# Relative-position attention followed by a routed mixture-of-experts feed-forward

A Trainium2 kernel in raw Bass, and a series of changes to it. Each change is traced through the code, then its result is given.

The attention phase runs 16 iterations of 32 heads each. For every head the tensor engine forms position and content scores in PSUM. The position scores pass through DRAM to be shifted and return into one of eight slots of `shifted`, where the vector engine adds the content scores and the scalar engine takes the exponential. The tensor engine then transposes the probabilities through the two banks of `tp`, the vector and scalar engines copy them into `pt`, and `times_values` multiplies `pt` by `val`. The feed-forward phase loops over eight experts, and during some of those passes it also mixes attention output into `mid` and stores it. Each engine runs its own instruction stream, and counting semaphores such as `t_full`, `t_out_dve`, `added` and `m_stored` order the reuse of buffers between engines.

## The inputs

The reference program's inputs, by name, type and shape:

~~~text
L0_attn_x: float32 [32, 512, 256]
L0_attn_Wq: float32 [256, 256]
L0_attn_bq: float32 [256]
L0_attn_Wk: float32 [256, 256]
L0_attn_bk: float32 [256]
L0_attn_Wv: float32 [256, 256]
L0_attn_bv: float32 [256]
L0_attn_Wp: float32 [256, 256]
L0_attn_bp: float32 [256]
L0_attn_Wo: float32 [256, 256]
L0_attn_bo: float32 [256]
L0_attn_u: float32 [1, 16, 1, 16]
L0_attn_v: float32 [1, 16, 1, 16]
L0_ffn_gate_w: float32 [256, 8]
L0_ffn_w1: float32 [8, 256, 1024]
L0_ffn_w2: float32 [8, 1024, 256]
~~~

## The kernel

This version passes the check below. Parts that the changes do not touch are left out, as marked.

~~~python
from contextlib import ExitStack
import numpy as np
import concourse.bass as bass
from concourse import mybir
ALU = mybir.AluOpType
ACT = mybir.ActivationFunctionType
F32 = mybir.dt.float32
F32R = mybir.dt.float32r
BF16 = mybir.dt.bfloat16
U32 = mybir.dt.uint32
AX_X = mybir.AxisListType.X
P = 128
D = 256
DC = D // P
B = 32
S = 512
TT = S // P
H = 16
HD = D // H
NQ = 4
QH = H // NQ
GH = 2
ROWS = P // GH
COPIES = ROWS // HD
MH = P // HD
NE = 8
F = 1024
FC = F // P
CAP = 2 * S // NE
HALF = B // 2
GB = 4
NG = B // GB
EPS = 1e-5
NEG = -3.0e38
SPLITS = ((0, 0), (0, 1), (1, 0))
def wait(eng, sem, value):
    if isinstance(value, int) and value <= 0:
        return
    eng.wait_ge(sem, value)
def wait_alone(eng, sem, value):
    wait(eng, sem, value)
    if not isinstance(value, int):
        eng.nop(nofuse=True)
class Shared:
    def __init__(self, nc, ctx):
        def sb(name, words, dt=F32):
            return ctx.enter_context(nc.sbuf_tensor(name, [P, words], dt))
# ... lines 48 to 52 left out
        self.x_in = [ctx.enter_context(nc.semaphore(f"x_in{s}")) for s in range(2)]
        self.w1_in = ctx.enter_context(nc.semaphore("w1_in"))
        self.w2_in = ctx.enter_context(nc.semaphore("w2_in"))
# ... lines 56 to 61 left out
def load_first(eng, w1, e, w1s):
    return eng.dma_start(w1s, w1[bass.ds(e, 1)].rearrange("o (c p) f -> p (o c) f", p=P))
# ... lines 64 to 67 left out
class Memory:
    def __init__(self, nc, ctx, phase):
        self.nc, self.ctx, self.phase = nc, ctx, phase
    def sb(self, name, shape, dt=F32):
        return self.ctx.enter_context(self.nc.sbuf_tensor(f"{self.phase}_{name}", shape, dt))
    def ps(self, name, shape):
        return self.ctx.enter_context(self.nc.psum_tensor(f"{self.phase}_{name}", shape, F32))
    def sem(self, name):
        return self.ctx.enter_context(self.nc.semaphore(f"{self.phase}_{name}"))
# ... lines 77 to 92 left out
def attention_phase(nc, x, gate_w, w, w1, w2, consts, xn_d, xt_d, xs_d, att_d, sums_d, shared):
    sin_d, ident_d, first_row_d, spread_d = consts
    NS = 4
    PACK = P // 4
    PICK_EVERY = 4
    LISTS_AT = 12
    LEAD = 5
    LAG = 2
    NX = 8
    NW = 4
    BH = 2 * H
    QUADS = 2 * NQ
    GROUPS = BH // GH
    NG8 = H // GH
    TILES = BH // MH
    QUERIES, KEYS = 0, 1
    ITERS = B // 2
    with ExitStack() as ctx:
# ... lines 111 to 145 left out
        first_row = m.sb("first_row", [P, 2])
        scores_t = pt[:, 0:2]
        probs = pt[:, 2:4].rearrange("p h (t r) -> p h t r", t=TT)
        small = osb[:, :, :, :].rearrange("p k h t -> p (k h t)")
        top, den, inv = (small[:, k * P:(k + 1) * P] for k in range(3))
        gw = small[:, 3 * P:3 * P + DC * (2 * PACK - NE)].rearrange("p (c n) -> p c n", c=DC)
        stats = small[:, 4 * P:4 * P + NS * TT * 6].rearrange("p (n t k) -> p n t k", n=NS, t=TT)
        mv = small[:, 5 * P:5 * P + NS * TT * 2].rearrange("p (n t k) -> p n t k", n=NS, t=TT)
        sd = small[:, 6 * P:6 * P + NS * TT].rearrange("p (n t) -> p n t", n=NS)
        rstd = small[:, 6 * P + NS * TT:6 * P + 2 * NS * TT].rearrange("p (n t) -> p n t", n=NS)
        eps = small[:, 7 * P:7 * P + 1]
        where = chosen[:, :].bitcast(U32).rearrange("p (h r) -> p h r", h=2)
        token = picks[:, :].bitcast(F32).rearrange("p (h r) -> p h r", h=2)
        quad = m.ps("quad", [P, 2, 2, S])
        xp, sp_ = quad[:, 0], quad[:, 1]
        tp = m.ps("tp", [P, 2, S])
        gate = sp_.rearrange("p h (t r) -> p h t r", t=TT)
        g3 = gate.rearrange("p h t (b e) -> p (h t b) e", e=NE)
        p3 = probs.rearrange("p h t (b e) -> p (h t b) e", e=NE)
        qn_k = qn[:, 1]
        op = m.ps("op", [P, S])
        mp = m.ps("mp", [P, S])
        bias_k, bias_p = vectors[:, 1], vectors[:, 2]
        gate_in = m.sem("gate_in")
        padded = m.sem("padded")
        spread_zero = m.sem("spread_zero")
# ... lines 172 to 259 left out
        def of_slot(kk):
            return kk % NX, kk // NX
# ... lines 262 to 264 left out
        with nc.Block() as block:
            @block.sync
            def _(sp):
# ... lines 268 to 278 left out
                load_x(0)
                sp.dma_start(ident[:, :], ident_d).then_inc(gate_in, 16)
                load_x(1)
                sp.wait_ge(padded, 1)
# ... lines 283 to 286 left out
                for kind in range(2):
                    for k in range(MH // GH):
                        rows = slice(k * GH * HD, (k + 1) * GH * HD)
                        at = spread_at[kind] + k * P
                        sp.dma_start(spread[rows, at:at + P].bitcast(F32), spread_d[rows, kind, 0]).then_inc(const_in, 16)
                sp.dma_start(first_row[:, :], first_row_d).then_inc(const_in, 16)
                sp.dma_start(sinus, sin_d.rearrange("(c p) t -> p c t", p=P)).then_inc(const_in, 16)
                for k, name in enumerate(("Wq", "Wk", "Wv", "Wp")):
                    sp.dma_start(wst[:, k], w[name].rearrange("(c p) n -> p c n", p=P)).then_inc(const_in, 16)
                for k, name in enumerate(("bq", "bk", "bp", "u", "v")):
                    sp.dma_start(vectors[:, k], w[name].rearrange("(c n) -> n c", c=DC), allow_slow_non_contiguous=True).then_inc(const_in, 16)
                sp.dma_start(bv[:, :], w["bv"].partition_broadcast(P)).then_inc(const_in, 16)
                for b in range(B):
# ... lines 300 to 308 left out
                def write_x(i, kk):
                    slot, turn = of_slot(kk)
                    wait_alone(sp, x_shifted[slot], (i * (BH // NX) + turn) * 16)
                    for half in range(2):
                        rows = slice(2 * half, 2 * half + 2)
                        wait_alone(sp, x_out, (i * BH + kk) * 2 + half + 1)
                        sp.dma_start(xs_d[slot].rearrange("(p t c) -> p t c", t=TT, c=S + 1)[:, rows], xo[:, kk % NW, rows]).then_inc(x_written[slot], 16)
                def store_o(i, q):
                    wait_alone(sp, o_out, i * QUADS + q + 1)
                    at = bass.ds(i * 2 + q // NQ, 1)
                    dst = att_d[at].rearrange("o (q h v) t -> (o q) v h t", q=NQ, h=QH)
                    for t in range(TT):
                        sp.dma_start(dst[q % NQ, :, :, t * P:(t + 1) * P], osb[32 * t:32 * t + HD, q % 2]).then_inc(o_stored[q % 2], 16)
                    for t in range(TT):
                        row = 32 * t + HD
# ... lines 324 to 330 left out
                def body(i):
                    first = isinstance(i, int) and i == 0
                    last = isinstance(i, int) and i == ITERS - 1
                    for kk in range(BH):
                        if not (last and kk + LEAD - 1 >= BH):
                            write_x(i, kk + LEAD - 1)
                        if kk % H == 4 and not last:
                            load_xt(i * 2 + 2 + kk // H)
                        if kk % QH == 0 and not (first and kk < 2 * QH):
                            store_o(i, kk // QH - 2)
                        if last and kk == BH - 2:
                            for k in range(NX):
                                sp.wait_ge(x_written[k], B * H // NX * 32)
                            load_first(sp, w1, 0, w1s).then_inc(shared.w1_in, 16)
                            load_second(sp, w2, 0, w2s).then_inc(shared.w2_in, 16)
# ... lines 346 to 352 left out
            def _(pool):
                pool.memset(spread[:, :].bitcast(F32), 0.0).then_inc(spread_zero, 1)
                pool.memset(val[:, :, :, :, :], 0.0).then_inc(ones_set, 1)
                wait_alone(pool, ones_set, 1)
                pool.memset(val[:, :, :, :, HD:HD + 1], 1.0).then_inc(ones_set, 1)
                pool.memset(xo[:, :, :, 0:1], 0.0).then_inc(edge_set, 1)
                def in_order(tile):
                    return tile.rearrange("p (q t) -> p t q", t=TT)
                def by_tile(tile):
                    return tile.rearrange("p (t q) -> p t q", t=TT)
                def split_queries(v, k, spread_full, high, low):
                    wait_alone(pool, spread_full, v * (MH // GH))
                    pool.tensor_copy(by_tile(qc[:, k, 0]), in_order(qn[:, k])).then_inc(high, 1)
                    wait_alone(pool, high, v + 1)
                    pool.tensor_tensor(by_tile(qc[:, k, 1]), in_order(qn[:, k]), by_tile(qc[:, k, 0].bitcast(F32)),
                                       ALU.subtract).then_inc(low, 1)
                def with_v(i, t):
                    v = i * TILES + t
                    wait_alone(pool, q_kept, v * 2 + 2)
                    split_queries(v, 1, qv_full, qv_high, qv_low)
                def with_u(i, t):
                    v = i * TILES + t
                    wait_alone(pool, q_kept, v * 2 + 2)
                    split_queries(v, 0, qu_full, qu_high, qu_low)
                def keys(i, t):
                    v = i * TILES + t
                    wait_alone(pool, k_kept, v + 1)
                    wait_alone(pool, kd_full, v * (MH // GH))
                    pool.tensor_copy(kc[:, 0], qn_k).then_inc(k_high, 1)
                    wait_alone(pool, k_high, v + 1)
                    pool.tensor_tensor(kc[:, 1], qn_k, kc[:, 0].bitcast(F32), ALU.subtract).then_inc(k_low, 1)
                def split_xt(b, s):
                    wait_alone(pool, xt_in, (b + 1) * 16)
                    wait_alone(pool, q_full, (b - 1) * (H // MH))
                    wait_alone(pool, k_full, (b - 1) * (H // MH))
                    wait_alone(pool, v_full, (b - 1) * 2)
                    pool.tensor_copy(xt[:, s, 0], xf[:, :, :]).then_inc(xt_high, 1)
                    wait_alone(pool, xt_high, b + 1)
                    pool.tensor_tensor(xt[:, s, 1], xf[:, :, :], xt[:, s, 0].bitcast(F32), ALU.subtract).then_inc(xt_low, 1)
                def read_x(i, kk):
                    slot, turn = of_slot(kk)
                    wait_alone(pool, x_written[slot], (i * (BH // NX) + turn + 1) * 32)
                    wait_alone(pool, t_full, (i * BH + kk - NX + 1) * TT)
                    pool.dma_start(shifted[:, slot], xs_d[slot][S:S + S * S].rearrange("(p t c) -> p t c", t=TT, c=S)).then_inc(x_shifted[slot], 16)
                split_xt(0, 0)
                pool.wait_ge(p_out_dve, NG8 // 2)
                pool.wait_ge(p_out_act, NG8 // 2)
                with_v(0, 0)
                keys(0, 0)
                with_u(0, 0)
                pool.wait_ge(p_low, DC)
                pool.wait_ge(w_low, 1)
# ... lines 405 to 412 left out
                def body(i):
                    last = isinstance(i, int) and i == ITERS - 1
                    for kk in range(BH):
                        t = kk // MH + 1
                        if not (last and kk + LEAD - 2 >= BH):
                            read_x(i, kk + LEAD - 2)
                        if kk % MH == 4 and not (last and t >= TILES):
                            keys(i, t)
                        if kk % MH == 5 and not (last and t >= TILES):
                            with_u(i, t)
                        if kk % MH == 6 and t % 2 and not last:
                            split_xt(i * 2 + 2 + t // 2, t // 2)
                        if kk % MH == MH - 1 and not (last and t + 1 >= TILES):
                            with_v(i, t + 1)
# ... lines 427 to 437 left out
            def _(act):
# ... lines 439 to 442 left out
                def copy_turned(b):
# ... lines 444 to 446 left out
                    act.activation(xts[:, b % NS].rearrange("p c (q t) -> p c q t", t=TT),
                                   quad[:, b % 2].rearrange("p c (t q) -> p c q t", t=TT), ACT.Copy).then_inc(copied, 1)
                def keep_positions(c):
                    act.wait_ge(p_full, c + 1)
# ... lines 451 to 464 left out
                for b in range(B):
# ... lines 466 to 472 left out
                    if b == 5:
                        act.activation(wqkv[:, 0], wst[:, 0:3], ACT.Copy).then_inc(w_high, 1)
                    if 6 <= b < 6 + NG8 // 2:
                        g = 2 * (b - 6) + 1
                        act.wait_ge(p_spread, g + 1)
                        act.activation(pos[:, g], op[:, :], ACT.Copy).then_inc(p_out_act, 1)
                    if b == 22:
                        act.wait_ge(biased, 2)
# ... lines 481 to 483 left out
                copy_turned(B - 1)
                def x_evacuate(i, kk, half):
                    if half == 0 and not (isinstance(i, int) and i * BH + kk < NW):
                        slot, turn = of_slot(kk - NW)
                        act.wait_ge(x_written[slot], (i * (BH // NX) + turn + 1) * 32)
                    act.wait_ge(x_full, (i * BH + kk) * 2 + half + 1)
                    act.activation(xo[:, kk % NW, 2 * half:2 * half + 2, 1:S + 1], xp[:, :, :], ACT.Copy).then_inc(x_out, 1)
                def exponential(i, kk, t):
                    act.wait_ge(added, (i * BH + kk) * TT + t + 1)
                    act.activation(shifted[:, kk % NX, t], shifted[:, kk % NX, t], ACT.Exp, bias=mn[:, kk % NX, t:t + 1],
                                   scale=-1.0).then_inc(exp_done, 1)
                def t_evacuate(i, kk):
                    n = i * BH + kk
                    act.wait_ge(t_full, (n + 1) * TT)
                    wait(act, o_full, n)
                    act.activation(pt[:, TT - 1], tp[:, 1], ACT.Copy).then_inc(t_out_act, 1)
                def o_evacuate(i, q):
                    u = i * QUADS + q
                    act.wait_ge(o_full, (u + 1) * QH)
                    wait(act, o_stored[q % 2], (u - q % 2) * (TT * 16))
                    act.activation(osb[:, q % 2].rearrange("p h t -> p (h t)"), op[:, :], ACT.Copy).then_inc(o_out, 1)
                act.wait_ge(edge_set, 1)
                for k in range(LEAD - 1):
                    x_evacuate(0, k, 0)
                    x_evacuate(0, k, 1)
                    if k == 0:
                        act.wait_ge(scored, B)
                        act.activation(scores_t, tp[:, :, :], ACT.Copy).then_inc(kept, 1)
                act.wait_ge(step, 2)
                act.activation(p3, p3, ACT.Exp).then_inc(exped, 1)
# ... lines 514 to 517 left out
                def body(i):
                    first = isinstance(i, int) and i == 0
                    last = isinstance(i, int) and i == ITERS - 1
                    for kk in range(BH):
                        positions = not (last and kk + LEAD >= BH)
                        queries = query_tile(kk - 1, last) if kk else None
                        keys = key_tile(kk - 1, last) if kk else None
                        if not (first and kk == 0):
                            exponential(i, kk - 1, 1)
                            exponential(i, kk - 1, 2)
                        if queries is not None:
                            keep_queries(i, queries)
                        if keys is not None:
                            keep_keys(i, keys)
                        if positions:
                            x_evacuate(i, kk + LEAD, 0)
                        if not (first and kk == 0):
                            exponential(i, kk - 1, 3)
                            exponential(i, kk, 0)
                        if positions:
                            x_evacuate(i, kk + LEAD, 1)
                        if not (first and kk < LAG):
                            t_evacuate(i, kk - LAG)
                        if kk % QH == 2 and not (first and kk < QH):
                            o_evacuate(i, kk // QH - 1)
# ... lines 543 to 550 left out
            def _(dve):
# ... lines 552 to 584 left out
                def kd_evacuate(i, g):
# ... lines 586 to 588 left out
                    dve.tensor_copy(kd[:, g % 2], mp[:, :]).then_inc(kd_out, 1)
                def stage_v(i, bb, half):
                    b = i * 2 + bb
                    dve.wait_ge(v_full, b * 2 + half + 1)
                    wait(dve, o_full, (b - 1) * H)
                    dve.tensor_tensor(val[:, bb % 2, 2 * half:2 * half + 2, :, 0:HD],
                                      mp[:, :].rearrange("p (t h v) -> p t h v", t=2, h=H),
                                      bv[:, :].rearrange("p (h v) -> p h v", h=H).unsqueeze(1).to_broadcast([P, 2, H, HD]),
                                      ALU.add).then_inc(v_ready, 1)
                def add(i, kk, t):
                    n = i * BH + kk
                    if t == 0:
                        slot, turn = of_slot(kk)
                        wait_alone(dve, x_shifted[slot], (i * (BH // NX) + turn + 1) * 16)
                    wait_alone(dve, s_full, n * TT + t + 1)
                    dve.tensor_tensor_reduce(out=shifted[:, kk % NX, t], in0=sp_[:, t % 2], in1=shifted[:, kk % NX, t], scale=-0.25,
                                             scalar=-NEG, op0=ALU.add, op1=ALU.min,
                                             accum_out=mn[:, kk % NX, t:t + 1]).then_inc(added, 1)
                def t_evacuate(i, kk, t):
                    n = i * BH + kk
                    dve.wait_ge(t_full, n * TT + t + 1)
                    if t == 0:
                        wait(dve, o_full, n)
                    dve.tensor_copy(pt[:, t], tp[:, t % 2]).then_inc(t_out_dve, 1)
                def pick(n):
                    k, j = divmod(n, 6)
                    h, eight = j % 2, slice(8 * k, 8 * k + 8)
                    wait(dve, taken[h], 3 * k + j // 2)
                    if j < 2:
                        dve.max(best[:, h, eight], rows[:, h]).then_inc(taken[h], 1)
                    elif j < 4:
                        dve.max_index(where[:, h, eight], best[:, h, eight], rows[:, h]).then_inc(taken[h], 1)
                    else:
                        dve.match_replace(rows[:, h], best[:, h, eight], rows[:, h], -1.0).then_inc(taken[h], 1)
                def list_tokens():
                    for h in range(2):
# ... lines 625 to 663 left out
                dve.wait_ge(by_token, 1)
                dve.tensor_reduce(top, g3, AX_X, ALU.max).then_inc(step, 1)
                dve.wait_ge(step, 1)
                over_experts = [P, B * TT, NE]
# ... lines 668 to 676 left out
                dve.wait_ge(by_expert, 1)
                dve.tensor_copy(rows[:, :, :], tp[:, :, :]).then_inc(row, 1)
                dve.wait_ge(row, 1)
                def body(i):
# ... lines 681 to 717 left out
            def _(pe):
                def turn_batch(b):
                    pe.wait_ge(normed, b + 1)
                    wait(pe, copied, b - 1)
                    for c in range(DC):
                        for t in range(TT):
                            ins = pe.transpose(quad[:, b % 2, c, t * P:(t + 1) * P], xn[:, b % NS, t, c * P:(c + 1) * P], ident[:, :])
                    ins.then_inc(turned, 1)
                def score(b):
                    pe.wait_ge(copied, b + 1)
                    group, v = b // 4, b % 4
                    of_group = slice(group % 4 * PACK, (group % 4 + 1) * PACK)
                    for c in range(DC):
                        ins = pe.matmul(tp[of_group, group // 4, :], gw[:, c, PACK - NE - v * NE:2 * PACK - NE - v * NE],
                                        xts[:, b % NS, c, :], start=(v == 0 and c == 0), stop=(v == 3 and c == DC - 1))
                    ins.then_inc(scored, 1)
                def project_positions(c):
                    for k in range(DC):
                        ins = pe.matmul((mp, op)[c][:, :], wst[:, 3, k, c * P:(c + 1) * P], sinus[:, k, :], start=(k == 0), stop=(k == DC - 1))
                    ins.then_inc(p_full, 1)
                def spread_out(bank, kind, g, high, low):
                    at = spread_at[kind] + g % (MH // GH) * P
                    pe.matmul(bank, spread[:, at:at + P], high, start=True, stop=False)
                    at = at - spread_back[kind]
                    return pe.matmul(bank, spread[:, at:at + P], low, start=False, stop=True)
                def spread_positions(g):
                    if g % 2:
                        wait(pe, p_out_act, g // 2)
                    else:
                        wait(pe, p_out_dve, g // 2)
                    c = g * GH // MH
                    spread_out((mp, op)[g % 2][:, :], KEYS, g, qc[:, c, 0], qc[:, c, 1]).then_inc(p_spread, 1)
                def project(k, t, sem):
                    s = t // DC % 2
# ... lines 752 to 759 left out
                def project_k(i, t):
                    project(1, t, k_full)
                def project_v(i, bb, half):
                    s = bb % 2
                    for t in range(2):
# ... lines 765 to 785 left out
                def odd_done(i, kk, last):
                    v_done = i * 4 + 2 + 2 * ((kk + 1) // H) + (1 if (kk + 1) % H > 9 else 0)
                    if kk % MH == 5 and query_tile(kk, last) is not None:
                        pe.wait_ge(q_kept, (i * TILES + query_tile(kk, last) + 1) * 2)
                    elif kk % MH == 3 and key_tile(kk, last) is not None:
                        pe.wait_ge(k_kept, i * TILES + key_tile(kk, last) + 1)
                    elif values_at(kk, last):
                        pe.wait_ge(v_ready, v_done)
                    elif lists_at(i, kk):
                        pe.wait_ge(picked, 2)
                    elif odd_group(kk, last) is not None:
                        pe.wait_ge(qv_out, i * GROUPS + odd_group(kk, last) + 1)
                def position(i, kk, t):
                    n = i * BH + kk
                    if t == 0:
                        pe.wait_ge(qv_out, i * GROUPS + kk // GH + 1)
                    if t % 2 == 0:
                        wait(pe, x_out, n * 2 + t // 2)
                    rows = of_head(kk)
                    ins = pe.matmul(xp[:, t % 2, :], qv[rows, kk // GH % 2, t * P:(t + 1) * P], pos[rows, kk // GH % NG8, :], start=True, stop=True)
                    if t % 2:
                        ins.then_inc(x_full, 1)
                def content(i, kk, t):
                    n = i * BH + kk
                    if t == 0:
                        pe.wait_ge(qu_out, i * GROUPS + kk // GH + 1)
                        pe.wait_ge(kd_out, i * GROUPS + kk // GH + 1)
                    wait(pe, added, n * TT + t - 1)
                    rows = of_head(kk)
                    pe.matmul(sp_[:, t % 2, :], qu[rows, kk // GH % 2, t * P:(t + 1) * P], kd[rows, kk // GH % 2, :],
                              start=True, stop=True).then_inc(s_full, 1)
                def scores(i, kk, half, last):
                    for t in (2 * half, 2 * half + 1):
                        ck, ct = (kk, t + 1) if t < TT - 1 else (kk + 1, 0)
                        if not (last and ck >= BH):
                            content(i, ck, ct)
                        if not (last and kk + LEAD >= BH):
                            position(i, kk + LEAD, t)
                def turn(i, kk, c):
                    n = i * BH + kk
                    pe.wait_ge(exp_done, (n + 1) * TT)
                    if c == 1:
                        wait(pe, t_out_act, n)
                    else:
                        wait(pe, t_out_dve, n * (TT - 1) + max(c - 1, 0))
                    for t in range(TT):
                        ins = pe.transpose(tp[:, c % 2, t * P:(t + 1) * P], shifted[:, kk % NX, t, c * P:(c + 1) * P], ident[:, :])
                    ins.then_inc(t_full, 1)
                def times_values(i, kk):
                    n = i * BH + kk
                    pe.wait_ge(v_ready, (i * 2 + kk // H + 1) * 2)
                    if kk % QH == 0:
                        wait(pe, o_out, i * QUADS + kk // QH)
                    for c in range(TT):
                        if c < TT - 1:
                            pe.wait_ge(t_out_dve, n * (TT - 1) + c + 1)
                        else:
                            pe.wait_ge(t_out_act, n + 1)
                        for t in range(TT):
                            ins = pe.matmul(op[32 * t:32 * t + HD + 1, kk % QH * P:(kk % QH + 1) * P], val[:, kk // H % 2, c, kk % H, :],
                                            pt[:, c, t * P:(t + 1) * P], start=(c == 0), stop=(c == TT - 1))
                    ins.then_inc(o_full, 1)
                pe.wait_ge(gate_in, 32)
                for b in range(B):
                    turn_batch(b)
                    if b:
# ... lines 852 to 908 left out
                for h in range(2):
                    for t in range(TT):
                        ins = pe.transpose(tp[:, h, t * P:(t + 1) * P], probs[:, h, t], ident[:, :])
                ins.then_inc(by_expert, 1)
                pe.wait_ge(q_kept, 4)
                pe.wait_ge(row, 1)
                def body(i):
                    first = isinstance(i, int) and i == 0
                    last = isinstance(i, int) and i == ITERS - 1
                    for kk in range(BH):
                        even, odd = even_group(kk, last), odd_group(kk, last)
                        values = values_at(kk, last)
                        turning = not (first and kk < LAG)
                        scores(i, kk, 0, last)
                        if not (first and kk < LAG + 1):
                            times_values(i, kk - LAG - 1)
                        if turning:
                            turn(i, kk - LAG, 0)
                            turn(i, kk - LAG, 1)
                        if even is not None:
                            if not (first and kk == 0):
                                odd_done(i, kk - 1, last)
                            if kk and odd_group(kk - 1, last) is None:
                                pe.wait_ge(qu_out, i * GROUPS + even)
                            spread_kd(i, even)
                        if odd is not None:
                            pe.wait_ge(qu_out, i * GROUPS + even_group(kk - 1, last) + 1)
                            spread_qv(i, odd)
                        scores(i, kk, 1, last)
                        if turning:
                            turn(i, kk - LAG, 2)
                            turn(i, kk - LAG, 3)
                        if even is not None:
                            pe.wait_ge(kd_out, i * GROUPS + even + 1)
                            spread_qu(i, even)
                        if odd is not None:
                            pe.wait_ge(qv_out, i * GROUPS + odd + 1)
                        if query_tile(kk, last) is not None:
                            project_q(i, query_tile(kk, last))
                        if key_tile(kk, last) is not None:
                            project_k(i, key_tile(kk, last))
                        if values:
                            project_v(i, *values)
                        if lists_at(i, kk):
                            pe.wait_ge(listed, 4)
                            for h in range(2):
                                pe.transpose(mp[:, h * P:(h + 1) * P], token[:, h], ident[:, :])
                                ins = pe.transpose(mp[:, (2 + h) * P:(3 + h) * P], best[:, h], ident[:, :])
                            ins.then_inc(back, 1)
                for i in range(ITERS):
                    body(i)
                times_values(ITERS, -LAG - 1)
                for k in range(LAG):
                    for t in range(TT):
                        turn(ITERS, k - LAG, t)
                    times_values(ITERS, k - LAG)
CONST_LOADS = 2 + 2 * (P // HD // GH) + 4 + 5 + 1
def ffn_phase(nc, x, Wo, bo, w1, w2, xn_d, shared, ffn_d, att_d, sums_d, inv_d, mid_d, out):
    MIX = 1
    with ExitStack() as ctx:
        m = Memory(nc, ctx, "ffn")
        ident = shared.ident
        picks = shared.picks[:, :].rearrange("p (b e) -> p b e", e=NE)
        probs = shared.chosen[:, :].rearrange("p (b e) -> p b e", e=NE)
# ... lines 973 to 1037 left out
        with nc.Block() as block:
            @block.sync
            def _(sp):
# ... lines 1041 to 1048 left out
                for g in range(NG):
                    rows = ffn_d[g * GB * S:(g + 1) * GB * S].rearrange("(p k r) d -> p k (r d)", p=P, r=TT)
                    sp.dma_start(rows, zero.unsqueeze(1).to_broadcast([P, GB * S // P // TT, TT * D])).then_inc(zeroed[g], 16)
                sp.wait_ge(inverted, 1)
                sp.dma_start(inv_d.rearrange(flat, g=P // B), sums[:, :]).then_inc(inv_stored, 16)
# ... lines 1054 to 1066 left out
                def store_mid(b, s):
                    wait_alone(sp, m_out, b + 1)
                    sp.dma_start(mid_d[bass.ds(b, 1)].rearrange("o (p t) d -> p (o t) d", p=P), mid[:, s]).then_inc(m_stored[s], 16)
# ... lines 1070 to 1087 left out
                def body(e, mixing=False):
                    last = isinstance(e, int) and e == NE - 1
                    if isinstance(e, int) and e == 0:
                        return
                    if not last and not mix_at(e, mixing):
                        load_w(e + 1)
                    if mix_at(e, mixing):
                        for g in range(NG):
                            b = (e - MIX) * NG + g
                            load_mid(b, g % 2)
                            if g == 1:
                                load_w(e + 1)
                            if not (e == MIX and g == 0):
                                store_mid(b - 1, (g - 1) % 2)
                    if last:
                        store_mid(B - 1, 1)
                        for s in range(2):
                            sp.wait_ge(m_stored[s], B // 2 * 16)
                        load_mids(0)
                        for g in range(NG):
                            if g + 1 < NG:
                                load_mids(g + 1)
                            load_sums(g)
                            store_out(g)
# ... lines 1112 to 1147 left out
            def _(act):
                def split_w1(e, f):
                    wait(act, up_full, (e * NG - 1) * FC + f + 1)
                    act.wait_ge(w1_in, (e + 1) * 16)
                    cols = slice(f * P, (f + 1) * P)
                    act.activation(w1p[:, 0, :, cols], w1s[:, :, cols], ACT.Copy).then_inc(w1_high, 1)
                def split_w2(e, half):
                    wait(act, (y_half, y_full)[half], e * NG * GB)
                    act.wait_ge(w2_in, (e + 1) * 16)
                    rows = slice(half * FC // 2, (half + 1) * FC // 2)
                    act.activation(w2p[:, 0, rows], w2s[:, rows, :], ACT.Copy).then_inc(w2_high, 1)
                def split_x(e, g):
                    t = e * NG + g
                    act.wait_ge(x_turned, t + 1)
                    wait(act, up_full, (t - 1) * FC)
                    act.activation(xp[:, g % 2, 0], tx[:, :, :], ACT.Copy).then_inc(x_high, 1)
                def round_sum(g, k):
                    b = g * GB + k
                    act.wait_ge(r_in[k], (g + 1) * 16)
                    wait(act, summed, b - 1)
                    act.activation(yb[:, k % 2], ysum[:, k], ACT.Copy).then_inc(rounded, 1)
                def body(e, mixing=False):
                    last = isinstance(e, int) and e == NE - 1
                    for g in range(NG):
                        t = e * NG + g
                        for f in range(FC):
                            act.wait_ge(up_full, t * FC + f + 1)
                            if f == 0:
                                wait(act, y_full, (t - 1) * GB)
                            act.activation(hp[:, g % 2, 0, f], up[:, f % 4], ACT.Gelu_apprx_tanh).then_inc(h_high, 1)
                            wait(act, h_low, t * FC + f - 1)
                            act.activation(hf[:, f % 2], up[:, f % 4], ACT.Gelu_apprx_tanh).then_inc(h_full, 1)
                            if g == NG - 1 and not last:
                                split_w1(e + 1, f)
                            if g == 0 and f >= FC - 2:
                                split_w2(e, f - (FC - 2))
                            if f == 2 and not (last and g == NG - 1):
                                split_x(e, g + 1)
                            if last and g >= 2 and f >= 4:
                                round_sum(g - 2, f - 4)
# ... lines 1188 to 1195 left out
            def _(dve):
# ... lines 1197 to 1207 left out
                def split_w1(e, f):
                    dve.wait_ge(w1_high, e * FC + f + 1)
                    cols = slice(f * P, (f + 1) * P)
                    dve.tensor_tensor(w1p[:, 1, :, cols], w1s[:, :, cols], w1p[:, 0, :, cols].bitcast(F32), ALU.subtract).then_inc(w1_low, 1)
                def split_w2(e, half):
                    dve.wait_ge(w2_high, e * 2 + half + 1)
                    rows = slice(half * FC // 2, (half + 1) * FC // 2)
                    dve.tensor_tensor(w2p[:, 1, rows], w2s[:, rows, :], w2p[:, 0, rows].bitcast(F32), ALU.subtract).then_inc(w2_low, 1)
                def mid_evacuate(b, s):
                    dve.wait_ge(biased, b + 1)
                    dve.wait_ge(a_full, b + 1)
                    wait(dve, m_stored[s], (b // 2) * 16 if isinstance(b, int) else (b - s) * 8)
                    dve.tensor_tensor(mid[:, s], ap, xi[:, s], ALU.add).then_inc(m_out, 1)
                def add_sum(g, k):
# ... lines 1222 to 1224 left out
                    dve.tensor_tensor(result(g, k), result(g, k), yb[:, k % 2], ALU.add).then_inc(summed, 1)
                def body(e, mixing=False):
                    first = isinstance(e, int) and e == 0
                    last = isinstance(e, int) and e == NE - 1
                    for g in range(NG):
                        t = e * NG + g
                        for f in range(FC):
                            dve.wait_ge(h_full, t * FC + f + 1)
                            dve.tensor_tensor(hp[:, g % 2, 1, f], hf[:, f % 2], hp[:, g % 2, 0, f].bitcast(F32),
                                              ALU.subtract).then_inc(h_low, 1)
                            if f == 2 and not (last and g == NG - 1):
                                split_x(e, g + 1)
                            if f % 2 and not (first and g == 0):
                                y_evacuate(e, g - 1, f // 2)
                            if g == NG - 1 and not last:
                                split_w1(e + 1, f)
                            if g == 0 and f >= FC - 2:
                                split_w2(e, f - (FC - 2))
                            if f == 6 and mix_at(e, mixing):
                                mid_evacuate((e - MIX) * NG + g, g % 2)
                            if last and g >= 2 and f >= 4:
                                add_sum(g - 2, f - 4)
                        if g == 1 and first:
                            dve.wait_ge(sums_in, 16)
                            dve.reciprocal(sums[:, :], sums[:, :]).then_inc(inverted, 1)
# ... lines 1250 to 1259 left out
            def _(pe):
                def down(e, g, k, half):
                    t = e * NG + g
                    if half == 0:
# ... lines 1264 to 1266 left out
                    if k == 0:
                        pe.wait_ge(w2_low, e * 2 + half + (1 if g >= 0 else -1))
                    for f in range(4 * half, 4 * half + 4):
                        for s, (hi, wi) in enumerate(SPLITS):
                            ins = pe.matmul(yp[:, k % 2, 0:D], hp[:, g % 2, hi, f, k * CAP:(k + 1) * CAP], w2p[:, wi, f, :],
                                            start=(f == 0 and s == 0), stop=(f == FC - 1 and s == 2))
                    ins.then_inc((y_half, y_full)[half], 1)
                def times_wo(e, g, b):
                    pe.wait_ge(divided, b + 1)
# ... lines 1276 to 1279 left out
                    ins.then_inc(a_full, 1)
                def turn(e, g, after_mix=None):
                    t = e * NG + g
                    pe.wait_ge(x_in[g % 2], (e * (NG // 2) + g // 2 + 1) * (GB * 16))
                    wait(pe, x_low, t)
                    if after_mix is not None:
                        wait(pe, m_out, after_mix + 1)
                    for c in range(DC):
                        for k in range(GB):
                            ins = pe.transpose(tx[:, c, k * CAP:(k + 1) * CAP], xg[:, g % 2, k, c * P:(c + 1) * P], ident[:, :])
                    ins.then_inc(x_turned, 1)
                def body(e, mixing=False):
                    first = isinstance(e, int) and e == 0
                    last = isinstance(e, int) and e == NE - 1
                    if isinstance(e, int) and e == MIX:
                        pe.wait_ge(wo_in, 32)
                    for g in range(NG):
                        t = e * NG + g
                        pe.wait_ge(x_low, t + 1)
                        for f in range(FC):
                            if g == 0:
                                pe.wait_ge(w1_low, e * FC + f + 1)
                            wait(pe, h_full, t * FC + f - 3)
                            for s, (wi, xi) in enumerate(SPLITS):
                                for c in range(DC):
                                    ins = pe.matmul(up[:, f % 4, :], w1p[:, wi, c, f * P:(f + 1) * P], xp[:, g % 2, xi, c, :],
                                                    start=(s == 0 and c == 0), stop=(s == 2 and c == DC - 1))
                            ins.then_inc(up_full, 1)
                            if f == 1 and not (last and g == NG - 1):
                                turn(e, g + 1, (e - MIX) * NG + g - 1 if mix_at(e, mixing) else None)
                            if f == 5 and mix_at(e, mixing):
                                times_wo(e, g, (e - MIX) * NG + g)
                            if not (first and g == 0):
                                down(e, g - 1, f // 2, f % 2)
# ... lines 1314 to 1318 left out
def build(nc, x, Wq, bq, Wk, bk, Wv, bv, Wp, bp, Wo, bo, u, v, gate_w, w1, w2, out):
    names = ("sinusoid", "ident", "first_row", "spread")
    c = {n: nc.inline_tensor(a, name=f"const_{n}").ap() for n, a in zip(names, shape_constants())}
    xn_d = nc.dram_tensor("xn_d", [B * S, D], F32).ap()
    xt_d = nc.dram_tensor("xt_d", [B, P, DC, S], F32).ap()
    ffn_d = nc.dram_tensor("ffn_d", [B * S, D], F32).ap()
    xs_d = nc.dram_tensor("xs_d", [S * P + 8 * S * (S + 1)], F32).ap()[S * P:].rearrange("(k n) -> k n", k=8)
    att_d = nc.dram_tensor("att_d", [B, D, S], F32).ap()
    sums_d = nc.dram_tensor("sums_d", [B, H, S], F32).ap()
    inv_d = nc.dram_tensor("inv_d", [B, H, S], F32).ap()
    mid_d = nc.dram_tensor("mid_d", [B, S, D], F32).ap()
# ... lines 1330 to 1336 left out
_INS = ["L0_attn_x", "L0_attn_Wq", "L0_attn_bq", "L0_attn_Wk", "L0_attn_bk", "L0_attn_Wv", "L0_attn_bv", "L0_attn_Wp",
        "L0_attn_bp", "L0_attn_Wo", "L0_attn_bo", "L0_attn_u", "L0_attn_v", "L0_ffn_gate_w", "L0_ffn_w1", "L0_ffn_w2"]
_OUTS = [((B, S, D), "float32")]
def kernel(**inputs):
# ... lines 1341 to 1346 left out
    for name in _INS:
        a = _np.ascontiguousarray(inputs[name])
        arrays[f"in_{name}_dram"] = a
        args.append(nc.dram_tensor(f"in_{name}_dram", a.shape, _mybir.dt.from_np(a.dtype), kind="ExternalInput").ap())
    for i, (shape, dtype) in enumerate(_OUTS):
        dt = _mybir.dt.from_np(_np.dtype(dtype))
        args.append(nc.dram_tensor(f"out_{i}_dram", shape, dt, kind="ExternalOutput").ap())
# ... lines 1354 to 1358 left out
~~~

## The check

Each version is built for the chip and then run in the instruction-level simulator with its race detector on. The run must end, and the outputs must be finite and agree with the reference within bounds. A version can fail by a data race (a PSUM bank conflict among them), a semaphore race, a deadlock, NaN or inf, wrong values, a read of memory that it has not written, or a refusal by the build. The simulator fills memory that was never written with NaN and refuses most reads of bytes that still belong to an earlier tile.

## Change 1, to the kernel above

~~~diff
--- before.py
+++ after.py
@@ -159,6 +159,9 @@
         quad = m.ps("quad", [P, 2, 2, S])
         xp, sp_ = quad[:, 0], quad[:, 1]
         tp = m.ps("tp", [P, 2, S])
+        def turned_to(half, r):
+            by_rows = pt[:, 2 * half:2 * half + 2].rearrange("p c (t r n) -> p (c t) r n", t=TT, r=2)
+            return by_rows[:, :, r]
         gate = sp_.rearrange("p h (t r) -> p h t r", t=TT)
         g3 = gate.rearrange("p h t (b e) -> p (h t b) e", e=NE)
         p3 = probs.rearrange("p h t (b e) -> p (h t b) e", e=NE)
@@ -496,7 +499,7 @@
                     n = i * BH + kk
                     act.wait_ge(t_full, (n + 1) * TT)
                     wait(act, o_full, n)
-                    act.activation(pt[:, TT - 1], tp[:, 1], ACT.Copy).then_inc(t_out_act, 1)
+                    act.activation(turned_to(1, 1), tp[:, 1], ACT.Copy).then_inc(t_out_act, 1)
                 def o_evacuate(i, q):
                     u = i * QUADS + q
                     act.wait_ge(o_full, (u + 1) * QH)
@@ -606,10 +609,10 @@
                                              accum_out=mn[:, kk % NX, t:t + 1]).then_inc(added, 1)
                 def t_evacuate(i, kk, t):
                     n = i * BH + kk
-                    dve.wait_ge(t_full, n * TT + t + 1)
+                    dve.wait_ge(t_full, n * TT + (2, 2, 4)[t])
                     if t == 0:
                         wait(dve, o_full, n)
-                    dve.tensor_copy(pt[:, t], tp[:, t % 2]).then_inc(t_out_dve, 1)
+                    dve.tensor_copy(turned_to(t // 2, t % 2), tp[:, t % 2]).then_inc(t_out_dve, 1)
                 def pick(n):
                     k, j = divmod(n, 6)
                     h, eight = j % 2, slice(8 * k, 8 * k + 8)
@@ -821,16 +824,22 @@
                             content(i, ck, ct)
                         if not (last and kk + LEAD >= BH):
                             position(i, kk + LEAD, t)
-                def turn(i, kk, c):
+                def turn(i, kk, half):
                     n = i * BH + kk
                     pe.wait_ge(exp_done, (n + 1) * TT)
-                    if c == 1:
+                    if half == 0:
+                        wait(pe, t_out_dve, n * (TT - 1))
                         wait(pe, t_out_act, n)
                     else:
-                        wait(pe, t_out_dve, n * (TT - 1) + max(c - 1, 0))
-                    for t in range(TT):
-                        ins = pe.transpose(tp[:, c % 2, t * P:(t + 1) * P], shifted[:, kk % NX, t, c * P:(c + 1) * P], ident[:, :])
-                    ins.then_inc(t_full, 1)
+                        pe.wait_ge(t_out_dve, n * (TT - 1) + 2)
+                    for c in range(2):
+                        keys = slice((2 * half + c) * P, (2 * half + c + 1) * P)
+                        for t in range(TT):
+                            at = slice((c * TT + t) * ROWS, (c * TT + t + 1) * ROWS)
+                            low = pe.transpose(tp[:, 0, at], shifted[0:ROWS, kk % NX, t, keys], ident[0:ROWS, 0:ROWS])
+                            high = pe.transpose(tp[:, 1, at], shifted[ROWS:P, kk % NX, t, keys], ident[ROWS:P, ROWS:P])
+                    low.then_inc(t_full, 1)
+                    high.then_inc(t_full, 1)
                 def times_values(i, kk):
                     n = i * BH + kk
                     pe.wait_ge(v_ready, (i * 2 + kk // H + 1) * 2)
@@ -838,8 +847,8 @@
                         wait(pe, o_out, i * QUADS + kk // QH)
                     for c in range(TT):
                         if c < TT - 1:
-                            pe.wait_ge(t_out_dve, n * (TT - 1) + c + 1)
-                        else:
+                            pe.wait_ge(t_out_dve, n * (TT - 1) + (2, 2, 3)[c])
+                        if c >= 2:
                             pe.wait_ge(t_out_act, n + 1)
                         for t in range(TT):
                             ins = pe.matmul(op[32 * t:32 * t + HD + 1, kk % QH * P:(kk % QH + 1) * P], val[:, kk // H % 2, c, kk % H, :],
@@ -924,7 +933,6 @@
                             times_values(i, kk - LAG - 1)
                         if turning:
                             turn(i, kk - LAG, 0)
-                            turn(i, kk - LAG, 1)
                         if even is not None:
                             if not (first and kk == 0):
                                 odd_done(i, kk - 1, last)
@@ -936,8 +944,7 @@
                             spread_qv(i, odd)
                         scores(i, kk, 1, last)
                         if turning:
-                            turn(i, kk - LAG, 2)
-                            turn(i, kk - LAG, 3)
+                            turn(i, kk - LAG, 1)
                         if even is not None:
                             pe.wait_ge(kd_out, i * GROUPS + even + 1)
                             spread_qu(i, even)
@@ -959,8 +966,8 @@
                     body(i)
                 times_values(ITERS, -LAG - 1)
                 for k in range(LAG):
-                    for t in range(TT):
-                        turn(ITERS, k - LAG, t)
+                    for half in range(2):
+                        turn(ITERS, k - LAG, half)
                     times_values(ITERS, k - LAG)
 CONST_LOADS = 2 + 2 * (P // HD // GH) + 4 + 5 + 1
 def ffn_phase(nc, x, Wo, bo, w1, w2, xn_d, shared, ffn_d, att_d, sums_d, inv_d, mid_d, out):
~~~

The change transposes each head in two passes of 64-row halves, with lower rows going to `tp[:, 0]` and upper rows to `tp[:, 1]`, and evacuates them through `turned_to` under regrouped waits. Two things are to be checked: whether `turned_to` puts every element of `tp` where `times_values` reads it in `pt`, and whether the `t_full`, `t_out_dve` and `t_out_act` counts order each reuse of `tp`.

Within a pass, row `r * 64 + n` of tile `t` and chunk offset `c` goes to `tp[:, r]`, column `(c * TT + t) * 64 + n`. `turned_to(half, r)` walks `pt[:, 2 * half + c]` at columns `t * 128 + r * 64 + n`, in the order c, t, n. Both sides list 512 elements alike, so `pt[:, c, t * P:(t + 1) * P]` holds chunk c, tile t.

`low` and `high` add 1 each per pass, so `t_full` gains 4 per head; matmuls finish in program order (the Trainium skill, "TensorE: Matmul & The Clock Gate"). Copies wait for 2, 2, 4 and 4, when their pass is complete. Pass 0 waits for all four copies of the previous head, and pass 1 for the two copies that empty both banks. Rows 0-63 write only bank `tp[:, 0]` and rows 64-127 only `tp[:, 1]`, so the two row tiles share no bank.

`times_values` waits for two vector copies before chunks 0 and 1, then for the third and the scalar copy. Pass 0's `t_out_act` wait closes no circle: the previous head's `times_values`, issued earlier, already needs that count.

Verdict: it passes the check.

Result: the version passed the check.

## Change 2, to the kernel above

~~~diff
--- before.py
+++ after.py
@@ -392,7 +392,7 @@
                 def read_x(i, kk):
                     slot, turn = of_slot(kk)
                     wait_alone(pool, x_written[slot], (i * (BH // NX) + turn + 1) * 32)
-                    wait_alone(pool, t_full, (i * BH + kk - NX + 1) * TT)
+                    wait_alone(pool, t_full, (i * BH + kk - NX + 1) * TT * 2)
                     pool.dma_start(shifted[:, slot], xs_d[slot][S:S + S * S].rearrange("(p t c) -> p t c", t=TT, c=S)).then_inc(x_shifted[slot], 16)
                 split_xt(0, 0)
                 pool.wait_ge(p_out_dve, NG8 // 2)
~~~

The change doubles the `t_full` count for which `read_x` waits before it issues the DMA that refills a slot of `shifted`. Two things are to be checked: whether the transposes of the slot's previous head have finished reading `shifted` when the DMA issues, and whether `t_full` can reach the awaited count without work that depends on that same load.

A slot of `shifted` is reused every `NX` = 8 heads, and the four `turn` calls of a head add 4 to `t_full`. The load of head n overwrites head n - 8, whose last transpose brings the count to (n - 7) * 4. The new line asks for (n - 7) * 8, which is more from head 8 on, so the slot has been read.

Head 13 asks for 48, so heads 0 to 11 must be fully turned. With `LAG` = 2, head 11 is turned at `kk` = 13, after `scores(i, kk, 0, last)`. That call issues `content` for head 13, t = 2, which waits for `added` >= 13 * 4 + 1 = 53. Heads 0 to 12 give 52.

The 53rd increment is `add` for head 13, t = 0, which waits for `x_shifted[5]` >= 32: head 13's own load, the second into slot 5. `t_full` stands at 44, so load, `add`, `content` and `turn` wait in a circle. Head 12 asks only for 40, reached at `kk` = 11 without its own load.

Verdict: it deadlocks.

Result: the version deadlocked.

~~~text
DeadlockException: Deadlock detected!
simulate(): machine quiescent with 13 timeline(s) still parked — deadlock:
  Core 0: PE waits for DVE, DVE waits for PL, PL waits for PE.
  Core 0: PE is stuck at I-29056 (Matmult, kernel.py:815): att_added (Sem191) is 52 and must be >= 53. DVE I-84200 (ISA, kernel.py:604) would add 1, but comes 2 instructions after I-17025, where DVE is stuck; 1995 more instructions would add to it.
  Core 0: DVE is stuck at I-17025 (EventSemaphore, just before kernel.py:604): att_x_shifted5 (Sem187) is 16 and must be >= 32. PL I-4117 (DMACopy, kernel.py:396) would add 16, but PL is stuck at it; 62 more instructions would add to it.
  Core 0: PL is stuck at I-4117 (DMACopy, kernel.py:396): att_t_full (Sem193) is 44 and must be >= 48. PE I-29084 (Matmult, kernel.py:832) would add 1, but comes 23 instructions after I-2905
~~~

## Change 3, on top of change 1

~~~diff
--- before.py
+++ after.py
@@ -159,9 +159,6 @@
         quad = m.ps("quad", [P, 2, 2, S])
         xp, sp_ = quad[:, 0], quad[:, 1]
         tp = m.ps("tp", [P, 2, S])
-        def turned_to(half, r):
-            by_rows = pt[:, 2 * half:2 * half + 2].rearrange("p c (t r n) -> p (c t) r n", t=TT, r=2)
-            return by_rows[:, :, r]
         gate = sp_.rearrange("p h (t r) -> p h t r", t=TT)
         g3 = gate.rearrange("p h t (b e) -> p (h t b) e", e=NE)
         p3 = probs.rearrange("p h t (b e) -> p (h t b) e", e=NE)
@@ -499,7 +496,7 @@
                     n = i * BH + kk
                     act.wait_ge(t_full, (n + 1) * TT)
                     wait(act, o_full, n)
-                    act.activation(turned_to(1, 1), tp[:, 1], ACT.Copy).then_inc(t_out_act, 1)
+                    act.activation(pt[:, TT - 1], tp[:, 1], ACT.Copy).then_inc(t_out_act, 1)
                 def o_evacuate(i, q):
                     u = i * QUADS + q
                     act.wait_ge(o_full, (u + 1) * QH)
@@ -609,10 +606,10 @@
                                              accum_out=mn[:, kk % NX, t:t + 1]).then_inc(added, 1)
                 def t_evacuate(i, kk, t):
                     n = i * BH + kk
-                    dve.wait_ge(t_full, n * TT + (2, 2, 4)[t])
+                    dve.wait_ge(t_full, n * TT + t + 1)
                     if t == 0:
                         wait(dve, o_full, n)
-                    dve.tensor_copy(turned_to(t // 2, t % 2), tp[:, t % 2]).then_inc(t_out_dve, 1)
+                    dve.tensor_copy(pt[:, t], tp[:, t % 2]).then_inc(t_out_dve, 1)
                 def pick(n):
                     k, j = divmod(n, 6)
                     h, eight = j % 2, slice(8 * k, 8 * k + 8)
@@ -740,9 +737,11 @@
                     ins.then_inc(p_full, 1)
                 def spread_out(bank, kind, g, high, low):
                     at = spread_at[kind] + g % (MH // GH) * P
-                    pe.matmul(bank, spread[:, at:at + P], high, start=True, stop=False)
+                    half = g % (MH // GH) * GH * HD // ROWS
+                    rows = slice(half * ROWS, (half + 1) * ROWS)
+                    pe.matmul(bank, spread[rows, at:at + P], high[rows], start=True, stop=False)
                     at = at - spread_back[kind]
-                    return pe.matmul(bank, spread[:, at:at + P], low, start=False, stop=True)
+                    return pe.matmul(bank, spread[rows, at:at + P], low[rows], start=False, stop=True)
                 def spread_positions(g):
                     if g % 2:
                         wait(pe, p_out_act, g // 2)
@@ -824,8 +823,14 @@
                             content(i, ck, ct)
                         if not (last and kk + LEAD >= BH):
                             position(i, kk + LEAD, t)
+                def turn_half(kk, c, t, rows):
+                    first_token = t * P + rows.start
+                    return pe.transpose(tp[:, c % 2, first_token:first_token + ROWS], shifted[rows, kk % NX, t, c * P:(c + 1) * P],
+                                        ident[rows, rows])
                 def turn(i, kk, half):
                     n = i * BH + kk
+                    low, high = slice(0, ROWS), slice(ROWS, P)
+                    first, second = 2 * half, 2 * half + 1
                     pe.wait_ge(exp_done, (n + 1) * TT)
                     if half == 0:
                         wait(pe, t_out_dve, n * (TT - 1))
@@ -847,8 +852,8 @@
                         wait(pe, o_out, i * QUADS + kk // QH)
                     for c in range(TT):
                         if c < TT - 1:
-                            pe.wait_ge(t_out_dve, n * (TT - 1) + (2, 2, 3)[c])
-                        if c >= 2:
+                            pe.wait_ge(t_out_dve, n * (TT - 1) + c + 1)
+                        else:
                             pe.wait_ge(t_out_act, n + 1)
                         for t in range(TT):
                             ins = pe.matmul(op[32 * t:32 * t + HD + 1, kk % QH * P:(kk % QH + 1) * P], val[:, kk // H % 2, c, kk % H, :],
~~~

The change returns the evacuations and waits to whole `pt[:, t]` chunks, defines `turn_half` and new names in `turn` while keeping its transposes, and limits `spread_out` to 64 contraction rows. Two things are to be checked: whether the `tp` layout that `turn` writes matches the `pt` chunks that `times_values` reads, and whether the rows chosen in `spread_out` hold every nonzero `spread` entry for group `g`.

`turn` still runs the loop of the version it starts from; `turn_half`, `first` and `second` are not used in it. In pass 0 it writes rows 0-63 of chunks 0 and 1 into `tp[:, 0]` at `(c * TT + t) * ROWS`, and rows 64-127 into `tp[:, 1]`. The copy `dve.tensor_copy(pt[:, t], tp[:, t % 2])` moves each bank straight into one chunk. Column 64 of `pt[:, 0]`, due to hold row 64 of tile 0, holds row 0 of tile 1. Column 256, due to hold chunk 0, holds keys 128-255.

In `spread_out`, block k = `g % (MH // GH)` is loaded on rows 32k to 32k + 31 by the printed DMA over a zeroed `spread`. `half` is k * 32 // 64, so blocks 0 and 1 lie in rows 0-63 and blocks 2 and 3 in rows 64-127; the selected rows contain that block. The second matmul's columns depend on `spread_back`, whose definition is left out, so they are not traced here.

The waits still cover each copy, and none asks for a higher count than before, so nothing stalls. `times_values` multiplies `val` chunk 0 by probabilities of other rows and other keys, and the attention sums are wrong for every head.

Verdict: it gives wrong values.

Result: the version gave wrong values.

~~~text
output 0 (32, 512, 256): relative error 1.558e-01 (under 2e-2 is asked for); farthest at (2, 9, 115): 1.8040528297424316 for 0.6446365714073181
~~~
